# A change to a kernel

A Trainium2 kernel in Tile for eight cores. Each change is traced through the code before it is run; then its result is given, and at the end why.

## The inputs

From the reference program:

~~~python
kernel_name = 'mk_xattn_ffn_d1_seqx_r4_626ebd'
~~~

The reference program's inputs, by name, type and shape, before any split over the cores:

~~~text
x: bfloat16 [2, 512, 512]
ctx_512: bfloat16 [2, 1024, 128]
L0_xattn_Wq: bfloat16 [2048, 512]
L0_xattn_w_kc_q: bfloat16 [16, 128, 384]
L0_xattn_w_kc_kv: bfloat16 [16, 128, 128]
L0_xattn_W_qr: bfloat16 [16, 384, 64]
L0_xattn_W_kr: bfloat16 [16, 128, 64]
L0_xattn_Wo: bfloat16 [512, 2048]
L0_ffn_gate_w: bfloat16 [2048, 512]
L0_ffn_gate_b: bfloat16 [2048]
L0_ffn_val_w: bfloat16 [2048, 512]
L0_ffn_val_b: bfloat16 [2048]
L0_ffn_out_w: bfloat16 [512, 2048]
L0_ffn_out_b: bfloat16 [512]
~~~

## The kernel

This version passes the check below. Parts that the changes do not touch are left out, as marked.

~~~python
import ml_dtypes
import numpy as np
import concourse.bass as bass
import concourse.tile as tile
from concourse import mybir
from concourse.libnrt import PhysicalAddress, logical_to_physical_core_id
from concourse.kernels.custom_comms.operand import get_peer_info
BF = mybir.dt.bfloat16
F8 = mybir.dt.float8e4
F32 = mybir.dt.float32
OP = mybir.AluOpType
AF = mybir.ActivationFunctionType
AX = mybir.AxisListType
ET = mybir.EngineType
HS = ("core_b", "hbm")
ALL = ("core_a", "core_b", "hbm")
ZLO = 1e-20
ZHI = 1e30
GE = (ET.PE, ET.DVE, ET.Activation, ET.Pool, ET.SP)
MAGIC = 12582912.0
GROUP = [list(range(8))]
def input_shard_spec():
# ... lines 23 to 35 left out
def _q_tables():
    inv = (1.0 / 10000.0 ** (np.arange(0, 384, 2, dtype=np.float32) / np.float32(384))).astype(np.float32)
    f = np.arange(512, dtype=np.float32)[:, None] * inv[None, :]
    sin = np.repeat(np.sin(f), 2, axis=-1).T
    cos = np.repeat(np.cos(f), 2, axis=-1).T
    sp = np.concatenate([sin[192:], -sin[:192]], axis=0)
    t = np.stack([cos.reshape(3, 128, 512), sp.reshape(3, 128, 512)])
    return np.ascontiguousarray(t.transpose(2, 1, 0, 3)).astype(ml_dtypes.bfloat16)
def _kv_tables():
    inv = (1.0 / 10000.0 ** (np.arange(0, 128, 2, dtype=np.float32) / np.float32(128))).astype(np.float32)
    f = np.arange(1024, dtype=np.float32)[:, None] * inv[None, :]
    sin = np.repeat(np.sin(f), 2, axis=-1)
    cos = np.repeat(np.cos(f), 2, axis=-1)
    sg = np.concatenate([-sin[:, :64], sin[:, 64:]], axis=1)
    t = np.stack([cos, sg]).reshape(2, 128, 8, 128)
    return np.ascontiguousarray(t.transpose(1, 0, 2, 3)).astype(ml_dtypes.bfloat16)
def _route(arm, r):
    lg = arm.logical - arm.logical % 8 + r
    pa = PhysicalAddress.from_phys(logical_to_physical_core_id(lg, arm.node_id_4), node_id=arm.node_id_4)
    return get_peer_info(arm.pa, pa)
def _some_engines(mask, n, start):
    bits = [i for i in range(16) if mask >> i & 1]
    return sum(1 << bits[(start + k) % len(bits)] for k in range(n))
def kernel(tc: tile.TileContext, ins: dict, outs: list) -> None:
    nc = tc.nc
    V, A, T, G, SP = nc.vector, nc.scalar, nc.tensor, nc.gpsimd, nc.sync
# ... lines 62 to 65 left out
    with (
        tc.tile_pool(name="w", bufs=1) as W,
        tc.tile_pool(name="work", bufs=2) as K,
        tc.tile_pool(name="ptp", bufs=4) as PTP,
        tc.tile_pool(name="ps_s", bufs=3, space=bass.MemoryType.PSUM) as PS,
        tc.tile_pool(name="ps_a", bufs=1, space=bass.MemoryType.PSUM) as PA,
        tc.tile_pool(name="ps_c", bufs=3, space=bass.MemoryType.PSUM) as PC,
        tc.manual_schedule(engines={ET.PE, ET.DVE, ET.Activation, ET.SP, ET.Pool}),
    ):
        xt = W.tile([128, 4, 512], BF, name="xt", tag="e6")
        xr = ins["x"][0, :, :].rearrange("(t p) d -> p t d", p=128)
        ident = W.tile([128, 128], BF, name="ident")
        wq = W.tile([128, 4, 512], BF, name="wq", tag="e7")
        wqs = ins["L0_xattn_Wq"][:, :].rearrange("(h p) d -> p h d", p=128)
        wqr = W.tile([128, 4, 3, 64], BF, name="wqr")
        wkr = W.tile([128, 4, 64], BF, name="wkr")
        wkcq = W.tile([128, 4, 384], BF, name="wkcq", tag="e9")
        wkcqs = ins["L0_xattn_w_kc_q"][:, :, :].rearrange("h k q -> k h q")
        ctx = W.tile([128, 8, 128], BF, name="ctx")
        kvtab = W.tile([128, 2, 8, 128], BF, name="kvtab_s", tag="e8")
        qtab = W.tile([128, 3, 2, 512], BF, name="qtab_s", tag="e1")
        SP.dma_start(out=xt[:, 0, :], in_=xr[:, 0, :])
        A.dma_start(out=xt[:, 1, :], in_=xr[:, 1, :])
        SP.dma_start(out=wq[:, 0, :], in_=wqs[:, 0, :])
        A.dma_start(out=ident[:], in_=ident_d[:])
        SP.dma_start(out=xt[:, 2, :], in_=xr[:, 2, :])
        A.dma_start(out=xt[:, 3, :], in_=xr[:, 3, :])
# ... lines 93 to 101 left out
        wgv = W.tile([128, 2, 2, 512], BF, name="wgv", tag="e2")
        for i, n in enumerate(("L0_ffn_gate_w", "L0_ffn_val_w")):
            SP.dma_start(out=wgv[:, i, :, :], in_=ins[n][:, :].rearrange("(j p) d -> p j d", p=128))
        wout = W.tile([128, 4, 256], BF, name="wout")
        SP.dma_start(out=wout[:], in_=ins["L0_ffn_out_w"][:, :].rearrange("(o p) h -> p o h", p=128))
        wkv = W.tile([128, 4, 128], BF, name="wkv")
        SP.dma_start(out=wkv[:], in_=ins["L0_xattn_w_kc_kv"][:, :, :].rearrange("h k d -> k h d"))
        wo = W.tile([128, 4, 512], BF, name="wo")
# ... lines 110 to 112 left out
        xown = W.tile([128, 512], BF, name="xown")
        SP.dma_start(out=xown[:], in_=ins["x"][0, bass.ds(grp * 128, 128), :])
        gbr = W.tile([2, 2048], BF, name="gbr")
        vb = W.tile([128, 2048], BF, name="vb")
        ob = W.tile([128, 512], BF, name="ob")
# ... lines 118 to 120 left out
        negh = W.tile([128, 4], F32, name="negh")
        V.memset(negh[:], -0.5)
        onesf = W.tile([128, 128], F32, name="onesf")
        V.memset(onesf[:], 1.0)
        c128 = W.tile([128, 1], F32, name="c128")
        V.memset(c128[:], 128.0 / 127.0)
        wz = W.tile([128, 512], BF, name="wz")
        V.memset(wz[:], 0.0)
        kvr = W.tile([128, 8, 136], BF, name="kvr")
        G.memset(kvr[:, :, 128:129], 1.0)
        dum = W.tile([128, 1], F32, name="dum")
        A.activation(out=dum[:], in_=negh[:, 0:1], func=AF.Exp)
        def psc(dt=F32):
            return PC.tile([128, 512] if dt == F32 else [128, 1024], dt, tag="c", name="psc")
        def warm(n, m=512, pool=None):
            if pool is None:
                wp = PA.tile([128, 512], F32, tag="av", name="wp")
            else:
                wp = PS.tile([128, 512], F32, tag="sc", name="wp")
            for _ in range(n):
                T.matmul(wp[:, 0:m], lhsT=wz[:, 0:128], rhs=wz[:, 0:m], start=True, stop=True)
        def a4(ap, a=4):
            return ap.rearrange("p (a b) -> p a b", a=a)
        def ecopy(eng, dst, srct):
            if eng is A:
                A.copy(out=dst, in_=srct)
            else:
                V.tensor_copy(out=dst, in_=srct)
        wqc = W.tile([128, 4, 512], BF, name="wqc", tag="e5")
        wqm = W.tile([128, 4], F32, name="wqm")
        wqT = W.tile([128, 4, 512], BF, name="wqT")
        wqrT = W.tile([128, 2, 448], BF, name="wqrT")
        wkrT = W.tile([128, 2, 128], BF, name="wkrT")
        wfold = W.tile([128, 4, 6, 128], BF, name="wfold")
        woT = W.tile([128, 4, 512], BF, name="woT")
        vo = W.tile([128, 2052], BF, name="vo")
        wom = W.tile([128, 4], F32, name="wom")
        wob = W.tile([128, 4], BF, name="wob")
        starts = [0, 128, 256, 192, 320, 64]
        def wq_tr(h, eng=None):
            pt = psc(BF)
            for d in range(4):
                T.transpose(pt[:, d * 128 : (d + 1) * 128], wqc[:, h, d * 128 : (d + 1) * 128], ident[:])
            if eng is V:
                V.tensor_copy(out=wqT[:, :, h * 128 : (h + 1) * 128], in_=a4(pt[:, 0:512]))
            else:
                A.copy(out=wqT[:, :, h * 128 : (h + 1) * 128], in_=a4(pt[:, 0:512]))
        def rope_tr(p, eng):
            pt = psc(BF)
            for c in range(3):
                for j in range(2):
                    T.transpose(
                        pt[64 * j : 64 * j + 64, c * 128 : (c + 1) * 128], wqr[:, 2 * p + j, c, :], ident[:]
                    )
            T.transpose(
                pt[:, 384:512], wkr[:, 2 * p : 2 * p + 2, :].rearrange("p h r -> p (h r)"), ident[:]
            )
            ecopy(eng, wqrT[:, p, 0:384].rearrange("p (a c) -> p c a", c=3), a4(pt[:, 0:384], 3))
            ecopy(eng, wkrT[:, p, :], pt[:, 384:512])
            V.tensor_copy(out=wqrT[:, p, 384:448], in_=wqrT[:, p, 0:64])
        def fold(h, eng):
            lo = 64 * (h % 2)
            for part in range(2):
                pf = psc()
                for c in range(3):
                    s0 = starts[part * 3 + c]
                    T.matmul(
                        pf[:, c * 128 : (c + 1) * 128],
                        lhsT=wqrT[lo : lo + 64, h // 2, s0 : s0 + 128],
                        rhs=wkrT[lo : lo + 64, h // 2, :], start=True, stop=True,
                    )
                dst = wfold[:, h, part * 3 : part * 3 + 3, :]
                if eng is A:
                    A.copy(out=dst, in_=a4(pf[:, 0:384], 3))
                else:
                    V.tensor_copy(out=dst, in_=a4(pf[:, 0:384], 3))
        def vo_tr(h):
            pt = psc(BF)
            for o in range(4):
                T.transpose(pt[:, o * 128 : (o + 1) * 128], wo[:, o, h * 128 : (h + 1) * 128], ident[:])
            hs = slice(h, h + 1)
            A.activation(out=woT[:, h, :], in_=pt[:, 0:512], func=AF.Identity, accum_out=wom[:, hs])
            V.tensor_scalar(out=wob[:, hs], in0=wom[:, hs], scalar1=1.0 / 512, scalar2=None, op0=OP.mult)
            V.tensor_scalar(out=wom[:, hs], in0=wom[:, hs], scalar1=-1.0 / 512, scalar2=None, op0=OP.mult)
            V.tensor_scalar(out=woT[:, h, :], in0=woT[:, h, :], scalar1=wom[:, hs], scalar2=None, op0=OP.add)
        def vo_mm(h, eng):
            pf = psc()
            T.matmul(pf[:], lhsT=wkv[:, h, :], rhs=woT[:, h, :], start=True, stop=True)
            ecopy(eng, vo[:, h * 512 : (h + 1) * 512], pf[:])
        def vo_mean():
            pf = psc()
            for h in range(4):
                T.matmul(pf[:, h : h + 1], lhsT=wkv[:, h, :], rhs=wob[:, h : h + 1], start=True, stop=True)
            V.tensor_copy(out=vo[:, 2048:2052], in_=pf[:, 0:4])
        mvx = W.tile([128, 2], F32, name="mvx")
        ones2 = W.tile([2, 512], BF, name="ones2")
        nmT = W.tile([2, 128], BF, name="nmT")
        nm2 = W.tile([128, 2], BF, name="nm2")
        def x_stat():
            st = K.tile([128, 6], F32, name="st")
            V.bn_stats(out=st[:], in_=xown[:])
            V.bn_aggr(out=mvx[:], in_=st[:])
            V.tensor_scalar(out=nm2[:, 0:1], in0=mvx[:, 0:1], scalar1=-1.0, scalar2=None, op0=OP.mult)
            V.scalar_tensor_tensor(
                out=nm2[:, 1:2], in0=mvx[:, 0:1], scalar=-1.0, in1=nm2[:, 0:1], op0=OP.mult, op1=OP.subtract
            )
        def fall_zero():
            for f in range(2):
                G.memset(fall[f][:], 0.0)
        def x_row():
            pn = psc(BF)
            T.transpose(pn[0:2, 0:128], nm2[:], ident[:])
            V.tensor_copy(out=nmT[:], in_=pn[0:2, 0:128])
        lnT = W.tile([128, 4, 512], BF, name="lnT", tag="f1")
        qpT = W.tile([128, 4, 512], BF, name="qpT")
        st_q = {}
        def qhk(h):
            pq = psc()
            for d in range(4):
                T.matmul(
                    pq[:], lhsT=wqT[:, d, h * 128 : (h + 1) * 128], rhs=lnT[:, d, :], start=d == 0, stop=d == 3
                )
            qT = K.tile([128, 512], BF, name="qT")
            A.copy(out=qT[:], in_=pq[:])
            st_q["qT"] = qT
            st_q["u"] = K.tile([128, 3, 2, 512], BF, name="u")
        def qbig(h, c):
            pb = psc()
            T.matmul(pb[:], lhsT=wkcq[:, h, c * 128 : (c + 1) * 128], rhs=st_q["qT"][:], start=True, stop=True)
            qb = K.tile([128, 512], BF, name="qb", tag="qT" if c == 2 else "qb")
            A.copy(out=qb[:], in_=pb[:])
            for k in range(2):
                V.tensor_tensor(out=st_q["u"][:, c, k, :], in0=qb[:], in1=qtab[:, c, k, :], op=OP.mult)
        def qrot(h, cs):
            if 0 in cs:
                st_q["pq2"] = psc()
            pq2 = st_q["pq2"]
            for c in cs:
                for k in range(2):
                    T.matmul(
                        pq2[:], lhsT=wfold[:, h, k * 3 + c, :], rhs=st_q["u"][:, c, k, :],
                        start=k + c == 0, stop=k + c == 3,
                    )
            if 2 in cs:
                V.tensor_tensor(out=qpT[:, h, :], in0=pq2[:], in1=rbc[:], op=OP.mult)
        mv = W.tile([128, 4, 2], F32, name="mv")
        ve = W.tile([128, 4], F32, name="ve")
        rstd = W.tile([128, 4], F32, name="rstd")
        rbc = W.tile([128, 512], F32, name="rbc")
        def ln_stats(t):
            st = K.tile([128, 6], F32, name="st")
            V.bn_stats(out=st[:], in_=xt[:, t, :])
            V.bn_aggr(out=mv[:, t, :], in_=st[:])
        def ln_rstd():
            V.tensor_scalar(out=ve[:], in0=mv[:, :, 1], scalar1=1e-5, scalar2=None, op0=OP.add)
            G.tensor_tensor(out=rstd[:], in0=ve[:], in1=negh[:], op=OP.pow)
        rhl = W.tile([128, 2, 4], BF, name="rhl")
        def ln_split():
            V.tensor_copy(out=rhl[:, 0, :], in_=rstd[:])
            V.tensor_tensor(out=rhl[:, 1, :], in0=rstd[:], in1=rhl[:, 0, :], op=OP.subtract)
        def ln_bcast():
            pr = psc()
            for t in range(4):
                for k in range(2):
                    T.matmul(
                        pr[:, t * 128 : (t + 1) * 128], lhsT=rhl[:, k, t : t + 1].broadcast_to([128, 128]),
                        rhs=ident[:], start=k == 0, stop=k == 1,
                    )
            A.copy(out=rbc[:], in_=pr[:])
        def x_tr(t):
            pt = psc(BF)
            for d in range(4):
                T.transpose(pt[:, d * 128 : (d + 1) * 128], xt[:, t, d * 128 : (d + 1) * 128], ident[:])
            A.copy(out=lnT[:, :, t * 128 : (t + 1) * 128], in_=a4(pt[:, 0:512]))
        pq0 = PS.tile([128, 512], F32, tag="sc", name="pq0")
        def qhk0(t):
            for d in range(4):
                T.matmul(
                    pq0[:, t * 128 : (t + 1) * 128], lhsT=wqT[:, d, 0:128], rhs=lnT[:, d, t * 128 : (t + 1) * 128],
                    start=d == 0, stop=d == 3,
                )
        ln_stats(0)
        ln_stats(1)
        stw = K.tile([128, 6], F32, name="st")
        mvw = W.tile([128, 2], F32, name="mvw")
        V.bn_stats(out=stw[:], in_=wq[:, 0, :])
        V.bn_aggr(out=mvw[:], in_=stw[:])
        V.tensor_scalar(out=wqc[:, 0, :], in0=wq[:, 0, :], scalar1=mvw[:, 0:1], scalar2=None, op0=OP.subtract)
# ... lines 309 to 311 left out
        kt = W.tile([128, 8, 128], BF, name="kt")
        kc = W.tile([128, 8, 128], BF, name="kc")
        G.tensor_tensor(out=kt[:, :, 0:64], in0=ctx[:, :, 64:128], in1=kvtab[:, 1, :, 0:64], op=OP.mult)
        fall = [W.tile([128, 8, 256], BF, name="fall%d" % f) for f in range(2)]
        warm(6)
        x_tr(0)
        x_tr(1)
        warm(1)
        x_tr(2)
        wq_tr(0)
        x_tr(3)
        warm(1)
        for t in range(4):
            qhk0(t)
        st_q["qT"] = K.tile([128, 512], BF, name="qT")
        st_q["u"] = K.tile([128, 3, 2, 512], BF, name="u")
        A.copy(out=st_q["qT"][:], in_=pq0[:])
        V.tensor_tensor(out=kt[:, :, 64:128], in0=ctx[:, :, 0:64], in1=kvtab[:, 1, :, 64:128], op=OP.mult)
        V.tensor_tensor(out=kc[:], in0=ctx[:], in1=kvtab[:, 0, :, :], op=OP.mult)
        ln_split()
        rope_tr(0, A)
        warm(1)
        V.tensor_tensor(out=kvr[:, :, 0:128], in0=kc[:], in1=kt[:], op=OP.add)
        kvrT = W.tile([128, 1024], BF, name="kvrT")
# ... lines 336 to 339 left out
        pk = PS.tile([128, 1024], BF, tag="sc", name="pk")
        for b in range(8):
            T.transpose(pk[:, b * 128 : (b + 1) * 128], kvr[:, b, 0:128], ident[:])
        A.copy(out=kvrT[:, 0:512], in_=pk[:, 0:512])
        ln_bcast()
        qrot(0, (0, 1))
        qrot(0, (2,))
        A.copy(out=kvrT[:, 512:1024], in_=pk[:, 512:1024])
        rope_tr(1, A)
        def wq_center(h):
            junk = K.tile([128, 1024], BF, name="junk", tag="ka")
            A.activation(out=junk[:, 0:512], in_=wq[:, h, :], func=AF.Identity, accum_out=wqm[:, h : h + 1])
            eng = V if h == 1 else G
            eng.tensor_scalar(
                out=wqm[:, h : h + 1], in0=wqm[:, h : h + 1], scalar1=1.0 / 512, scalar2=None, op0=OP.mult
            )
            eng.tensor_scalar(
                out=wqc[:, h, :], in0=wq[:, h, :], scalar1=wqm[:, h : h + 1], scalar2=None, op0=OP.subtract
            )
        wq_center(1)
        G.memset(ones2[:], 1.0)
        wsrc = (wgv[:, 0, :, :], wgv[:, 1, :, :], wout[:, :, :])
        asum = W.tile([128, 3], F32, name="asum")
        hp = W.tile([128, 3], F32, name="hp")
        hn = W.tile([128, 3], F32, name="hn")
        gsc = W.tile([128, 3], F32, name="gsc")
        wgvT = W.tile([128, 2, 4, 256], BF, name="wgvT")
        woutT = W.tile([128, 2, 512], BF, name="woutT")
        wgvA = [W.tile([128, 8, 4, 256], BF, name="wgvA%d" % i) for i in range(2)]
        woutA = W.tile([128, 8, 2, 512], BF, name="woutA")
        def gam_sum(i, eng):
            if eng is A:
                junk = K.tile([128, 1024], BF, name="junk", tag="ka")
                A.activation(
                    out=junk[:], in_=wsrc[i].rearrange("p a b -> p (a b)"), func=AF.Abs,
                    accum_out=asum[:, i : i + 1],
                )
                return
            V.tensor_reduce(
                out=asum[:, i : i + 1], in_=wsrc[i].rearrange("p a b -> p (a b)"), axis=AX.X, op=OP.add,
                apply_absolute_value=True,
            )
        gall = W.tile([16, 8, 3], F32, name="gall")
        def gam_send():
            pg = psc()
            T.matmul(pg[0:16, 0:3], lhsT=onesf[:, 0:16], rhs=asum[:], start=True, stop=True)
            gs = W.tile([16, 3], F32, name="gs")
            V.tensor_copy(out=gs[:], in_=pg[0:16, 0:3])
            with tc.collective(replica_groups=GROUP, shared_outs=[gall[:]], sems=1) as cc:
                inc = cc.remote_dma_broadcast_einops(
                    gall[:], gs[:], remote_sem=cc.sems[0], repeat="R p f -> S p R f"
                )
                cc.wait_inc(cc.sems[0], inc, acquire=[gall[:]])
        def gam_get():
            pg2 = psc()
            T.matmul(
                pg2[:, 0:24], lhsT=onesf[0:16, :], rhs=gall[:].rearrange("p a b -> p (a b)"), start=True, stop=True
            )
            gam = W.tile([128, 3], F32, name="gam")
            V.tensor_reduce(out=gam[:], in_=pg2[:, 0:24].rearrange("p (r f) -> p f r", f=3), axis=AX.X, op=OP.add)
            V.tensor_scalar(
                out=gam[:], in0=gam[:], scalar1=1.0 / (16 * 2048 * 512), scalar2=1e-5, op0=OP.mult, op1=OP.max
            )
            V.tensor_scalar(out=hp[:], in0=gam[:], scalar1=0.5, scalar2=None, op0=OP.mult)
            V.tensor_scalar(out=hn[:], in0=gam[:], scalar1=-0.5, scalar2=None, op0=OP.mult)
            V.tensor_scalar(out=gsc[:], in0=gam[:], scalar1=1.0 / 127.0, scalar2=None, op0=OP.mult)
        st_w = {}
        def tern_q(i):
            sf = wsrc[i].rearrange("p a b -> p (a b)")
            lo = K.tile([128, 1024], BF, name="tlo", tag="ka")
            hi = K.tile([128, 1024], BF, name="thi", tag="kc")
            qw = K.tile([128, 1024], BF, name="qw", tag="kb")
            V.tensor_scalar(out=lo[:], in0=sf, scalar1=hn[:, i : i + 1], scalar2=None, op0=OP.is_lt)
            V.tensor_scalar(out=hi[:], in0=sf, scalar1=hp[:, i : i + 1], scalar2=None, op0=OP.is_gt)
            V.tensor_tensor(out=qw[:], in0=hi[:], in1=lo[:], op=OP.subtract)
            st_w[i] = qw
        def tern_t(i, eng):
            qw = st_w[i]
            pt = psc(BF)
            if i < 2:
                for d in range(4):
                    for j in range(2):
                        T.transpose(
                            pt[:, d * 256 + j * 128 : d * 256 + (j + 1) * 128],
                            qw[:, j * 512 + d * 128 : j * 512 + (d + 1) * 128], ident[:],
                        )
                ecopy(eng, wgvT[:, i, :, :].rearrange("p a b -> p (a b)"), pt[:])
            else:
                for j in range(2):
                    for o in range(4):
                        T.transpose(
                            pt[:, j * 512 + o * 128 : j * 512 + (o + 1) * 128],
                            qw[:, o * 256 + j * 128 : o * 256 + (j + 1) * 128], ident[:],
                        )
                st_w["pt2"] = pt
        def tern_e2():
            V.tensor_copy(out=woutT[:].rearrange("p a b -> p (a b)"), in_=st_w["pt2"][:])
        ctxA = W.tile([128, 4, 3, 128], BF, name="ctxA")
        ctxB = W.tile([128, 512], BF, name="ctxB")
        zA = W.tile([128, 3, 4], F32, name="zA")
        st_a = {}
        def S(h, lb):
            sc = PS.tile([128, 512], F32, tag="sc", name="sc")
            T.matmul(sc[:], lhsT=kvrT[:, lb * 128 : (lb + 1) * 128], rhs=qpT[:, h, :], start=True, stop=True)
            pe = PTP.tile([128, 512], BF, name="pe")
            A.activation(out=pe[:], in_=sc[:], func=AF.Exp)
            st_a[lb] = pe
        def AV(h, lb):
            if lb == 0:
                st_a["av"] = PA.tile([128, 4, 256], F32, tag="av", name="av")
            av = st_a["av"]
            for sb in range(4):
                T.matmul(
                    av[:, sb, 0:129], lhsT=st_a[lb][:, sb * 128 : (sb + 1) * 128], rhs=kvr[:, lb, 0:129],
                    start=lb == 0 and sb % 2 == 0, stop=lb == 7 and sb % 2 == 1,
                )
        def norm(h):
            av = st_a["av"]
            rz = K.tile([128, 4], F32, name="rz")
            V.reciprocal(out=rz[:], in_=av[:, :, 128])
            if h == 3:
                guard(av[:, :, 128], 4, "b")
            cn = K.tile([128, 4, 128], BF, name="cn")
            for f in range(2) if h == 3 else [slice(0, 4)]:
                fs = slice(2 * f, 2 * f + 2) if h == 3 else f
                n = 2 if h == 3 else 4
                V.tensor_tensor(
                    out=cn[:, fs, :], in0=av[:, fs, 0:128],
                    in1=rz[:, fs].unsqueeze(2).broadcast_to([128, n, 128]), op=OP.mult,
                )
            if h < 3:
                V.tensor_copy(out=zA[:, h, :], in_=av[:, :, 128])
            st_a["cn"] = cn
        def cn_tr(h):
            pt = psc(BF)
            for sb in range(4):
                T.transpose(pt[:, sb * 128 : (sb + 1) * 128], st_a["cn"][:, sb, :], ident[:])
            V.tensor_copy(out=ctxA[:, :, h, :], in_=a4(pt[:, 0:512]))
        def run(fs):
            for f in fs:
                f[0](*f[1:])
        rcA = W.tile([128, 4, 3, 128], BF, name="rcA")
        rcB = W.tile([128, 4, 128], BF, name="rcB")
# ... lines 483 to 485 left out
        w1v = wgvA[1][:].rearrange("p r b c -> p r (b c)")
        wov = woutA[:].rearrange("p r a b -> p r (a b)")
        def open_group():
            voA.extend(W.tile([128, 2052], BF, name="voA%d" % g, tag=t) for g, t in enumerate(("e6", "e7", "e5", "e8")))
            st_c["cm"] = tc.collective(
                replica_groups=GROUP, shared_outs=[rcA[:], rcB[:], w0v, w1v, wov] + [v[:] for v in voA], sems=10, stream="p"
            )
            st_c["cc"] = st_c["cm"].__enter__()
        def group_send(i, srcf, dstf, local=False):
            cc = st_c["cc"]
            for arm in tc.SwitchCoreId([ET.Pool], n=128):
                r = arm.logical % 8
                base = r - r % 4
                trs = []
                for j in range(4):
                    if local and j == r % 4:
                        continue
                    pi = _route(arm, base + j)
                    n = 5 if local else 4
                    trs.append(
                        bass.RemoteDMATransfer(
                            dma_engine_mask=_some_engines(pi.peer_dma_mask, n, n * ((j - r - 1) % 4)),
                            srcs=[srcf(j)],
                            dsts=[bass.Dst(dstf(r % 4), rid=pi.peer_routing_id, pnc=pi.peer_pid,
                                           write_sem=cc.sems[i].sem)],
                        )
                    )
                cc.remote_dma_fused(trs, local_sem=cc.sems[6 + i])
                if local:
                    G.tensor_copy(out=dstf(r % 4), in_=srcf(r % 4))
        def wcast(i, dst, srct):
            cc = st_c["cc"]
            cc.remote_dma_broadcast_einops(
                dst, srct, remote_sem=cc.sems[3 + i], repeat="R p f -> S p R f",
                local_sem=cc.sems[9] if i == 0 else None,
            )
        def w_send(i):
            wcast(i, (w0v, w1v)[i], wgvT[:, i, :, :].rearrange("p b c -> p (b c)"))
        def vo_send():
            open_group()
            group_send(
                0, lambda j: vo[:], lambda g: voA[g][:], True
            )
        zst = {}
        def guard(z, n, tag):
            c1 = W.tile([128, n], F32, name="zc1" + tag)
            c2 = W.tile([128, n], F32, name="zc2" + tag)
            zcn = W.tile([128, 1], F32, name="zcn" + tag)
            V.tensor_scalar(out=c1[:], in0=z, scalar1=ZLO, scalar2=None, op0=OP.is_ge)
            V.scalar_tensor_tensor(
                out=c2[:], in0=z, scalar=ZHI, in1=c1[:], op0=OP.is_le, op1=OP.mult, accum_out=zcn[:]
            )
            zst[tag] = zcn
        def flag(tag, eng):
            pz = PC.tile([128, 512], F32, tag="c", name="pz")
            T.matmul(pz[0:1, 0:1], lhsT=zst[tag][:], rhs=onesf[:, 0:1], start=True, stop=True)
            zi = W.tile([1, 1], mybir.dt.int32, name="zi" + tag)
            ecopy(eng, zi[:], pz[0:1, 0:1])
            zst[tag] = zi
        def fallback(off, qs, dst, pp):
            def fps(dt=F32):
                return pp[0].tile([128, 512] if dt == F32 else [128, 1024], dt, tag=pp[1], name="fps")
            m2 = K.tile([128, 2], F32, name="m2")
            nm = K.tile([128, 1], F32, name="nm")
            for f in range(2):
                sc = fps()
                T.matmul(sc[:], lhsT=qs, rhs=kvrT[:, 512 * f : 512 * f + 512], start=True, stop=True)
                V.tensor_reduce(out=m2[:, f : f + 1], in_=sc[:], axis=AX.X, op=OP.max)
            V.tensor_reduce(out=nm[:], in_=m2[:], axis=AX.X, op=OP.max)
            V.tensor_scalar(out=nm[:], in0=nm[:], scalar1=-1.0, scalar2=None, op0=OP.mult)
            pf = K.tile([128, 1024], BF, name="pf", tag="u")
            for f in range(2):
                sc = fps()
                T.matmul(sc[:], lhsT=qs, rhs=kvrT[:, 512 * f : 512 * f + 512], start=True, stop=True)
                A.activation(out=pf[:, 512 * f : 512 * f + 512], in_=sc[:], func=AF.Exp, bias=nm[:])
            pT = fps(BF)
            for lb in range(8):
                T.transpose(pT[:, lb * 128 : (lb + 1) * 128], pf[:, lb * 128 : (lb + 1) * 128], ident[:])
            pfT = K.tile([128, 1024], BF, name="pfT", tag="u")
            V.tensor_copy(out=pfT[:], in_=pT[:])
# ... lines 566 to 571 left out
            rzf = K.tile([128, 1], F32, name="rzf")
            V.reciprocal(out=rzf[:], in_=avf[:, 128:129])
            cnf = K.tile([128, 128], BF, name="cnf")
            V.tensor_scalar(out=cnf[:], in0=avf[:, 0:128], scalar1=rzf[:], scalar2=None, op0=OP.mult)
            pc = fps(BF)
            T.transpose(pc[:, 0:128], cnf[:], ident[:])
            V.tensor_copy(out=dst, in_=pc[:, 0:128])
        def redo(tag, full, hs):
            good = nc.values_load(zst[tag][0:1, 0:1], engines=GE, min_val=0, max_val=full)
            with tc.If(good < full):
                with tc.For_i(0, 4, 1) as it:
                    off = it * 128
                    for h in hs:
                        if h == 3:
                            dst = ctxB[:, bass.ds(off, 128)]
                        else:
                            dst = ctxA[:].rearrange("p a b c -> p (a b c)")[:, bass.ds(it * 384 + h * 128, 128)]
                        fallback(off, qpT[:, h, bass.ds(off, 128)], dst, (PS, "sc") if tag == "b" else (PC, "c"))
        def guard_a():
            guard(zA[:].rearrange("p a b -> p (a b)"), 12, "a")
        def send_a():
            redo("a", 1536, (0, 1, 2))
            group_send(
                1, lambda j: ctxA[:, j, :, :].rearrange("p a b -> p (a b)"),
                lambda g: rcA[:, g, :, :].rearrange("p a b -> p (a b)"),
            )
        fills = {
            0: {2: [(wq_tr, 1, V), (wq_center, 2), (gam_sum, 0, V), (gam_sum, 1, V)],
                3: [(fold, 1, V), (gam_sum, 2, A)], 8: [(x_stat,)], 9: [(wq_tr, 2), (gam_send,), (vo_tr, 0), (fall_zero,)]},
            1: {2: [(fold, 2, V), (wq_center, 3)], 3: [(vo_mm, 0, V), (vo_tr, 1)], 4: [(vo_tr, 2)], 5: [(vo_mm, 1, A)],
                6: [(vo_tr, 3)], 7: [(vo_mm, 2, V), (wq_tr, 3)],
                8: [(x_row,), (vo_mm, 3, V), (vo_mean,), (vo_send,)], 9: [(gam_get,)]},
            2: {2: [(fold, 3, V), (tern_q, 0)], 5: [(tern_t, 0, V), (w_send, 0)]},
            3: {2: [(guard_a,)], 3: [(flag, "a", V)], 4: [(send_a,), (tern_q, 1)], 6: [(tern_q, 2)], 8: [(tern_t, 1, A)]},
        }
        for h in range(4):
            def fill(k):
                run(fills[h].get(k, []))
            more = h < 3
            for lb in range(3):
                S(h, lb)
            if 0 < h < 3:
                qhk(h + 1)
            if h == 3:
                cn_tr(2)
            fill(2)
            AV(h, 0)
            S(h, 3)
            if h == 0:
                qhk(1)
            fill(3)
            if 0 < h < 3:
                qbig(h + 1, 0)
            AV(h, 1)
            S(h, 4)
            fill(4)
            if more:
                qbig(h + 1, min(h, 1))
            AV(h, 2)
# ... lines 631 to 633 left out
            fill(5)
            if more:
                qbig(h + 1, 1 + min(h, 1))
            AV(h, 3)
            S(h, 6)
            fill(6)
            if h == 0:
                qbig(1, 2)
            elif more:
                qrot(h + 1, (0,))
            AV(h, 4)
            S(h, 7)
            fill(7)
            if more:
                qrot(h + 1, (0, 1) if h == 0 else (1,))
            AV(h, 5)
            if more:
                qrot(h + 1, (2,))
            fill(8)
            AV(h, 6)
            fill(9)
            AV(h, 7)
            norm(h)
        gbb = W.tile([128, 1024], BF, name="gbb", tag="e9")
        SP.dma_start(out=gbb[:], in_=ins["L0_ffn_gate_b"][0:1024].unsqueeze(0).partition_broadcast(128))
        xs = [psc(), psc()]
        for f in range(2):
            T.matmul(xs[f][:, 0:256], lhsT=ident[:], rhs=xown[:, 256 * f : 256 * f + 256], start=True, stop=False)
            T.matmul(xs[f][:, 0:256], lhsT=nmT[:], rhs=ones2[:, 0:256], start=False, stop=False)
        flag("b", A)
        tern_t(2, V)
        def xs_mm(g, h):
            for f in range(2):
                T.matmul(
                    xs[f][:, 0:256], lhsT=rcA[:, g, h, :] if h < 3 else rcB[:, g, :],
                    rhs=voA[g][:, h * 512 + 256 * f : h * 512 + 256 * f + 256],
                    start=False, stop=g == 3 and h == 3,
                )
        def xm_mm(g, h):
            T.matmul(
                pmn[:, 0:1], lhsT=rcA[:, g, h, :] if h < 3 else rcB[:, g, :],
                rhs=voA[g][:, 2048 + h : 2049 + h], start=g + h == 0, stop=g == 3 and h == 3,
            )
        cc = st_c["cc"]
        cc.wait_inc(cc.sems[0], 15, acquire=[v[:] for v in voA])
        cc.wait_inc(cc.sems[1], 16, acquire=[rcA[:]])
        for f in range(2):
            pt = PS.tile([128, 1024], BF, tag="sc", name="pt3")
            for k in range(2):
                T.transpose(pt[:, k * 128 : (k + 1) * 128], st_a["cn"][:, 2 * f + k, :], ident[:])
            ecopy(A, ctxB[:, 256 * f : 256 * f + 256], pt[:, 0:256])
        redo("b", 512, (3,))
        group_send(2, lambda j: ctxB[:, j * 128 : (j + 1) * 128], lambda g: rcB[:, g, :])
        w_send(1)
        for g in range(4):
            for h in range(3):
                xs_mm(g, h)
        tern_e2()
        wcast(2, wov, woutT[:].rearrange("p a b -> p (a b)"))
        cc.wait_inc(cc.sems[2], 16, acquire=[rcB[:]])
        for g in range(4):
            xs_mm(g, 3)
        A.activation(out=dum[:], in_=negh[:, 0:1], func=AF.Silu)
        ve2 = W.tile([128, 1], F32, name="ve2")
        rs2 = W.tile([128, 1], F32, name="rs2")
        sqj = K.tile([128, 512], BF, name="sqj", tag="qb")
        v2h = W.tile([128, 2], F32, name="v2h")
        mxh = W.tile([128, 2], F32, name="mxh")
        for f in range(2):
            A.activation(
                out=sqj[:, 256 * f : 256 * f + 256], in_=xs[f][:, 0:256], func=AF.Square, scale=512.0**-0.5,
                accum_out=v2h[:, f : f + 1],
            )
            V.tensor_reduce(
                out=mxh[:, 1 - f : 2 - f], in_=xs[1 - f][:, 0:256], axis=AX.X, op=OP.max, apply_absolute_value=True
            )
        mx = W.tile([128, 1], F32, name="mx")
        V.tensor_scalar(
            out=mx[:], in0=mxh[:, 0:1], scalar1=mxh[:, 1:2], scalar2=1e-5 * 1e-5**0.5, op0=OP.max, op1=OP.max
        )
        imx = W.tile([128, 1], F32, name="imx")
        V.reciprocal(out=imx[:], in_=mx[:])
        warm(3)
        pmn = PS.tile([128, 512], F32, tag="sc", name="pmn")
        for g in range(4):
            for h in range(4):
                xm_mm(g, h)
        warm(5)
        xq = W.tile([128, 512], BF, name="xq")
        xq1 = W.tile([128, 512], F32, name="xq1", tag="e4")
        xqT = W.tile([128, 4, 128], BF, name="xqT")
        xb = W.tile([128, 512], F32, name="xb", tag="e8")
        sls = [slice(0, 256), slice(256, 512)]
        A.activation(
            out=xq1[:, sls[1]], in_=xs[1][:, 0:256], func=AF.Relu, scale=imx[:], bias=c128[:]
        )
        V.tensor_scalar(
            out=xq1[:, sls[0]], in0=xs[0][:, 0:256], scalar1=imx[:], scalar2=127.0, op0=OP.mult, op1=OP.mult
        )
        V.tensor_scalar(
            out=xq1[:, sls[0]], in0=xq1[:, sls[0]], scalar1=127.0, scalar2=MAGIC, op0=OP.min, op1=OP.add
        )
        V.tensor_scalar(
            out=xq[:, sls[0]], in0=xq1[:, sls[0]], scalar1=MAGIC - 128.0, scalar2=MAGIC, op0=OP.max, op1=OP.subtract
        )
        V.tensor_scalar(
            out=xq1[:, sls[1]], in0=xq1[:, sls[1]], scalar1=127.0, scalar2=255.0, op0=OP.mult, op1=OP.min
        )
        V.tensor_scalar(
            out=xq[:, sls[1]], in0=xq1[:, sls[1]], scalar1=MAGIC, scalar2=MAGIC + 128.0, op0=OP.add, op1=OP.subtract
        )
        ptx = [PS.tile([128, 1024], BF, tag="sc", name="ptx") for _ in range(2)]
        for f in range(2):
            for d in range(2):
                T.transpose(
                    ptx[f][:, d * 128 : (d + 1) * 128], xq[:, f * 256 + d * 128 : f * 256 + (d + 1) * 128], ident[:]
                )
            ecopy((A, V)[f], xqT[:, 2 * f : 2 * f + 2, :].rearrange("p a b -> p (a b)"), ptx[f][:, 0:256])
            if f == 0:
                warm(1, 256)
        V.scalar_tensor_tensor(
            out=ve2[:], in0=v2h[:, 0:1], scalar=1e-5, in1=v2h[:, 1:2], op0=OP.add, op1=OP.add
        )
        G.tensor_tensor(out=rs2[:], in0=ve2[:], in1=negh[:, 0:1], op=OP.pow)
        gx = W.tile([128, 1], F32, name="gx")
        V.tensor_scalar(out=gx[:], in0=mx[:], scalar1=rs2[:], scalar2=1e-5, op0=OP.mult, op1=OP.max)
        sgv = W.tile([128, 2], F32, name="sgv")
        V.tensor_scalar(out=sgv[:], in0=gsc[:, 0:2], scalar1=gx[:], scalar2=None, op0=OP.mult)
        isg = W.tile([128, 1], F32, name="isg")
        V.reciprocal(out=isg[:], in_=sgv[:, 0:1])
        hl = W.tile([128, 2], BF, name="hl")
        V.tensor_copy(out=hl[:, 0:1], in_=isg[:])
        V.tensor_tensor(out=hl[:, 1:2], in0=isg[:], in1=hl[:, 0:1], op=OP.subtract)
        hlT = W.tile([2, 128], BF, name="hlT")
        hh = W.tile([128, 4, 512], F32, name="hh", tag="e1")
        hm = W.tile([128, 6], F32, name="hm")
        V.memset(hm[:, 5:6], 1e-5)
        hf = hh[:].rearrange("p a b -> p (a b)")
        x3 = W.tile([128, 512], F32, name="x3", tag="e4")
        mt = W.tile([128, 1], F32, name="mt")
        V.tensor_tensor(out=mt[:], in0=pmn[:, 0:1], in1=mvx[:, 0:1], op=OP.add)
        for f in range(2):
            A.activation(out=x3[:, sls[f]], in_=xs[f][:, 0:256], func=AF.Identity, bias=mt[:])
        G.tensor_tensor(out=xb[:], in0=x3[:], in1=ob[:], op=OP.add)
        cc.wait_inc(cc.sems[6], 15, acquire_for_writing=[vo[:]], block_collective=True)
        cc.wait_inc(cc.sems[7], 16, acquire_for_writing=[ctxA[:]], block_collective=True)
        cc.wait_inc(cc.sems[8], 16, acquire_for_writing=[ctxB[:]], block_collective=True)
        cc.wait_inc(
            cc.sems[9], nc.gpsimd.remote_dma_broadcast_local_sem_inc,
            acquire_for_writing=[wgvT[:, 0, :, :].rearrange("p b c -> p (b c)")], block_collective=True,
        )
        cc.wait_inc(cc.sems[3], 16, acquire=[w0v])
        cc.wait_inc(cc.sems[4], 16, acquire=[w1v])
        cc.wait_inc(cc.sems[5], 16, acquire=[wov])
        st_c["cm"].__exit__(None, None, None)
        chunks = ((0, 512), (512, 512), (1024, 512), (1536, 256), (1792, 256))
        def hmax(c):
            c0, w = chunks[c]
            V.tensor_reduce(
                out=hm[:, c : c + 1], in_=hf[:, c0 : c0 + w], axis=AX.X, op=OP.max, apply_absolute_value=True
            )
        def bias_row():
            ph = psc(BF)
            T.transpose(ph[0:2, 0:128], hl[:], ident[:])
            V.tensor_copy(out=hlT[:], in_=ph[0:2, 0:128])
        def wsl(c, i, d):
            c0, w = chunks[c]
            if w == 512:
                return wgvA[i][:, 2 * c : 2 * c + 2, d, :]
            return wgvA[i][:, c0 // 256, d, :]
        gas, vas = {}, {}
        def gate_mm(c, ds=(0, 1, 2, 3)):
            c0, w = chunks[c]
            if 0 in ds:
                gas[c] = PS.tile([128, 512], F32, tag="sc", name="ga")
            for d in ds:
                T.matmul(
                    gas[c][:, 0:w], lhsT=xqT[:, d, :], rhs=wsl(c, 0, d), start=d == 0, stop=d == 3 and c < 2
                )
            if c >= 2:
                T.matmul(gas[c][:, 0:w], lhsT=hlT[:], rhs=gbr[:, c0 : c0 + w], start=False, stop=True)
        def val_mm(c):
            c0, w = chunks[c]
            vas[c] = psc()
            for d in range(4):
                T.matmul(vas[c][:, 0:w], lhsT=xqT[:, d, :], rhs=wsl(c, 1, d), start=d == 0, stop=d == 3)
        g2s, v1s = {}, {}
        def gate_ev(c):
            c0, w = chunks[c]
            cs = slice(c0, c0 + w)
            g2s[c] = K.tile([128, 512], F32, name="g2", tag="kb")
            if c < 2:
                g1 = K.tile([128, 512], F32, name="g1", tag="ka")
                V.scalar_tensor_tensor(
                    out=g1[:], in0=gas[c][:], scalar=sgv[:, 0:1], in1=gbb[:, cs], op0=OP.mult, op1=OP.add
                )
                A.activation(out=g2s[c][:], in_=g1[:], func=AF.Silu)
            else:
                A.activation(out=g2s[c][:, 0:w], in_=gas[c][:, 0:w], func=AF.Silu, scale=sgv[:, 0:1])
        def val_ev(c):
            c0, w = chunks[c]
            cs = slice(c0, c0 + w)
            v1s[c] = K.tile([128, 512], F32, name="v1", tag="kc")
            if c == 1:
                A.activation(out=v1s[c][:], in_=vas[c][:], func=AF.Identity, scale=sgv[:, 1:2])
                G.tensor_tensor(out=v1s[c][:], in0=v1s[c][:], in1=vb[:, cs], op=OP.add)
            else:
                V.scalar_tensor_tensor(
                    out=v1s[c][:, 0:w], in0=vas[c][:, 0:w], scalar=sgv[:, 1:2], in1=vb[:, cs], op0=OP.mult, op1=OP.add
                )
        def hprod(c):
            c0, w = chunks[c]
            V.tensor_tensor(out=hf[:, c0 : c0 + w], in0=g2s[c][:, 0:w], in1=v1s[c][:, 0:w], op=OP.mult)
# ... lines 847 to 877 left out
        mh = W.tile([128, 1], F32, name="mh")
        V.tensor_reduce(out=mh[:], in_=hm[:], axis=AX.X, op=OP.max)
        imh = W.tile([128, 1], F32, name="imh")
        V.reciprocal(out=imh[:], in_=mh[:])
        warm(17)
        hqT = W.tile([128, 16, 128], BF, name="hqT", tag="f1")
        po = [PA.tile([128, 512], F32, tag="av", name="po2a"), PS.tile([128, 512], F32, tag="sc", name="po2b")]
        q1 = [K.tile([128, 512], F32, name="q1", tag=("ka", "kb", "kb", "kc")[c]) for c in range(4)]
        hq = [K.tile([128, 512], BF, name="hq", tag=("qT", "qT", "qb", "qb")[c]) for c in range(4)]
        pts = {}
        def q_r(c):
            A.activation(out=q1[c][:], in_=hh[:, c, :], func=AF.Relu, scale=imh[:], bias=c128[:])
# ... lines 890 to 903 left out
        def q_v1(c):
            V.tensor_scalar(out=q1[c][:], in0=q1[c][:], scalar1=127.0, scalar2=255.0, op0=OP.mult, op1=OP.min)
        def q_v2(c):
            V.tensor_scalar(
                out=hq[c][:], in0=q1[c][:], scalar1=MAGIC, scalar2=MAGIC + 128.0, op0=OP.add, op1=OP.subtract
            )
        def q_t0(f):
            pts[0] = psc(BF)
            for j in range(2):
                T.transpose(
                    pts[0][:, j * 128 : (j + 1) * 128], hq[0][:, 256 * f + j * 128 : 256 * f + (j + 1) * 128], ident[:]
                )
            ecopy((V, A)[f], hqT[:, 2 * f : 2 * f + 2, :].rearrange("p a b -> p (a b)"), pts[0][:, 0:256])
        def q_t(c):
            pts[c] = psc(BF)
            for j in range(4):
                T.transpose(pts[c][:, j * 128 : (j + 1) * 128], hq[c][:, j * 128 : (j + 1) * 128], ident[:])
        def q_e(c, eng):
            dst = hqT[:, 4 * c : 4 * c + 4, :].rearrange("p a b -> p (a b)")
            if eng is A:
                A.copy(out=dst, in_=pts[c][:, 0:512])
            else:
                V.tensor_copy(out=dst, in_=pts[c][:, 0:512])
        def q_mm(ks, f):
            for k in ks:
                T.matmul(
                    po[f][:, 0:256], lhsT=hqT[:, k, :], rhs=woutA[:, k // 2, k % 2, 256 * f : 256 * f + 256],
                    start=k == 0, stop=k == 15,
                )
# ... lines 933 to 960 left out
        so = W.tile([128, 1], F32, name="so")
        V.tensor_scalar(out=so[:], in0=mh[:], scalar1=gsc[:, 2:3], scalar2=None, op0=OP.mult)
        fin = W.tile([128, 2, 256], BF, name="fin")
# ... lines 964 to 984 left out
        for f in range(2):
            (SP if f == 0 else A).dma_start(out=oview[:, :, 256 * f : 256 * f + 256], in_=fall[f][:])
~~~

## The check

Each version is built for the chip and then run in the instruction-level simulator with its race detector on. The run must end, and the outputs must be finite and agree with the reference within bounds. A version can fail by a data race, a semaphore race, a deadlock, NaN or inf, wrong values, a read of memory that it has not written, or a refusal by the build. The simulator fills memory that was never written with NaN and refuses most reads of bytes that still belong to an earlier tile. Tile gives a tile its slot at its first write; tiles of one tag take their slots in the order in which the code first writes them, while other ready work may be reordered; a deadlock over slots is found when the kernel is built. The race detector takes semaphore waits and drains, with what follows from them, as order. Queue order serves between TensorE's matmuls and transposes, except in the row-tile case below; on another engine it does not order a compute instruction's write after an earlier compute instruction's read, whatever the distance. It also counts as data races, when nothing orders them, two engines on one PSUM bank and 32-partition quadrant, reads included; two matmuls from different row tiles of one tiling mode into one bank and quadrant; and two Pool instructions in which different Q7 cores both read or both write the same 16 partitions, the cores being counted from each operand's start partition. A wait on an engine's compute instruction covers its earlier compute instructions. Most reads of SBUF or PSUM bytes last written under another tensor's name are refused, padding included.

## Change 1, to the kernel above

~~~diff
--- before.py
+++ after.py
@@ -415,7 +415,7 @@
             st_w[i] = qw
         def tern_t(i, eng):
             qw = st_w[i]
-            pt = psc(BF)
+            pt = psc(BF) if i < 2 else PA.tile([128, 1024], BF, tag="av", name="pt2")
             if i < 2:
                 for d in range(4):
                     for j in range(2):
@@ -432,8 +432,8 @@
                             qw[:, o * 256 + j * 128 : o * 256 + (j + 1) * 128], ident[:],
                         )
                 st_w["pt2"] = pt
-        def tern_e2():
-            V.tensor_copy(out=woutT[:].rearrange("p a b -> p (a b)"), in_=st_w["pt2"][:])
+        def tern_e2(j):
+            A.copy(out=woutT[:, j, :], in_=st_w["pt2"][:, 512 * j : 512 * j + 512])
         ctxA = W.tile([128, 4, 3, 128], BF, name="ctxA")
         ctxB = W.tile([128, 512], BF, name="ctxB")
         zA = W.tile([128, 3, 4], F32, name="zA")
@@ -537,7 +537,7 @@
             )
             zst[tag] = zcn
         def flag(tag, eng):
-            pz = PC.tile([128, 512], F32, tag="c", name="pz")
+            pz = PS.tile([128, 512], F32, tag="sc", name="pz") if tag == "b" else psc()
             T.matmul(pz[0:1, 0:1], lhsT=zst[tag][:], rhs=onesf[:, 0:1], start=True, stop=True)
             zi = W.tile([1, 1], mybir.dt.int32, name="zi" + tag)
             ecopy(eng, zi[:], pz[0:1, 0:1])
@@ -595,6 +595,12 @@
                 1, lambda j: ctxA[:, j, :, :].rearrange("p a b -> p (a b)"),
                 lambda g: rcA[:, g, :, :].rearrange("p a b -> p (a b)"),
             )
+        xs = []
+        def xs_init():
+            xs.extend((psc(), psc()))
+            for f in range(2):
+                T.matmul(xs[f][:, 0:256], lhsT=ident[:], rhs=xown[:, 256 * f : 256 * f + 256], start=True, stop=False)
+                T.matmul(xs[f][:, 0:256], lhsT=nmT[:], rhs=ones2[:, 0:256], start=False, stop=False)
         fills = {
             0: {2: [(wq_tr, 1, V), (wq_center, 2), (gam_sum, 0, V), (gam_sum, 1, V)],
                 3: [(fold, 1, V), (gam_sum, 2, A)], 8: [(x_stat,)], 9: [(wq_tr, 2), (gam_send,), (vo_tr, 0), (fall_zero,)]},
@@ -602,7 +608,7 @@
                 6: [(vo_tr, 3)], 7: [(vo_mm, 2, V), (wq_tr, 3)],
                 8: [(x_row,), (vo_mm, 3, V), (vo_mean,), (vo_send,)], 9: [(gam_get,)]},
             2: {2: [(fold, 3, V), (tern_q, 0)], 5: [(tern_t, 0, V), (w_send, 0)]},
-            3: {2: [(guard_a,)], 3: [(flag, "a", V)], 4: [(send_a,), (tern_q, 1)], 6: [(tern_q, 2)], 8: [(tern_t, 1, A)]},
+            3: {2: [(guard_a,)], 3: [(xs_init,), (flag, "a", V)], 4: [(send_a,), (tern_q, 1)], 6: [(tern_q, 2)], 8: [(tern_t, 1, A)]},
         }
         for h in range(4):
             def fill(k):
@@ -656,12 +662,6 @@
             norm(h)
         gbb = W.tile([128, 1024], BF, name="gbb", tag="e9")
         SP.dma_start(out=gbb[:], in_=ins["L0_ffn_gate_b"][0:1024].unsqueeze(0).partition_broadcast(128))
-        xs = [psc(), psc()]
-        for f in range(2):
-            T.matmul(xs[f][:, 0:256], lhsT=ident[:], rhs=xown[:, 256 * f : 256 * f + 256], start=True, stop=False)
-            T.matmul(xs[f][:, 0:256], lhsT=nmT[:], rhs=ones2[:, 0:256], start=False, stop=False)
-        flag("b", A)
-        tern_t(2, V)
         def xs_mm(g, h):
             for f in range(2):
                 T.matmul(
@@ -677,19 +677,25 @@
         cc = st_c["cc"]
         cc.wait_inc(cc.sems[0], 15, acquire=[v[:] for v in voA])
         cc.wait_inc(cc.sems[1], 16, acquire=[rcA[:]])
-        for f in range(2):
+        order = [(g, h) for g in range(4) for h in range(3)]
+        def xs_next(n):
+            for _ in range(n):
+                xs_mm(*order.pop(0))
+        def ctx_tr(f):
             pt = PS.tile([128, 1024], BF, tag="sc", name="pt3")
             for k in range(2):
                 T.transpose(pt[:, k * 128 : (k + 1) * 128], st_a["cn"][:, 2 * f + k, :], ident[:])
             ecopy(A, ctxB[:, 256 * f : 256 * f + 256], pt[:, 0:256])
+        xs_next(2)
+        flag("b", A)
+        xs_next(1)
+        ctx_tr(0)
+        xs_next(1)
+        ctx_tr(1)
         redo("b", 512, (3,))
         group_send(2, lambda j: ctxB[:, j * 128 : (j + 1) * 128], lambda g: rcB[:, g, :])
         w_send(1)
-        for g in range(4):
-            for h in range(3):
-                xs_mm(g, h)
-        tern_e2()
-        wcast(2, wov, woutT[:].rearrange("p a b -> p (a b)"))
+        xs_next(8)
         cc.wait_inc(cc.sems[2], 16, acquire=[rcB[:]])
         for g in range(4):
             xs_mm(g, 3)
@@ -713,12 +719,12 @@
         )
         imx = W.tile([128, 1], F32, name="imx")
         V.reciprocal(out=imx[:], in_=mx[:])
-        warm(3)
+        tern_t(2, None)
         pmn = PS.tile([128, 512], F32, tag="sc", name="pmn")
         for g in range(4):
             for h in range(4):
                 xm_mm(g, h)
-        warm(5)
+        warm(5, pool=PS)
         xq = W.tile([128, 512], BF, name="xq")
         xq1 = W.tile([128, 512], F32, name="xq1", tag="e4")
         xqT = W.tile([128, 4, 128], BF, name="xqT")
@@ -750,11 +756,13 @@
                 )
             ecopy((A, V)[f], xqT[:, 2 * f : 2 * f + 2, :].rearrange("p a b -> p (a b)"), ptx[f][:, 0:256])
             if f == 0:
-                warm(1, 256)
+                tern_e2(0)
         V.scalar_tensor_tensor(
             out=ve2[:], in0=v2h[:, 0:1], scalar=1e-5, in1=v2h[:, 1:2], op0=OP.add, op1=OP.add
         )
         G.tensor_tensor(out=rs2[:], in0=ve2[:], in1=negh[:, 0:1], op=OP.pow)
+        tern_e2(1)
+        wcast(2, wov, woutT[:].rearrange("p a b -> p (a b)"))
         gx = W.tile([128, 1], F32, name="gx")
         V.tensor_scalar(out=gx[:], in0=mx[:], scalar1=rs2[:], scalar2=1e-5, op0=OP.mult, op1=OP.max)
         sgv = W.tile([128, 2], F32, name="sgv")
~~~

### Trace

1. Hunks in order.
- `tern_t`: for i=2 the tile moves from PC tag "c" to PA tag "av", [128,1024] BF, 2 KiB, one bank.
- `tern_e2(j)`: ScalarE copies one 512-column half of `pt2` into `woutT[:, j, :]`; before, VectorE copied it whole.
- `flag`: for "b" `pz` moves to PS "sc"; for "a" it is `psc()`.
- `xs_init`: the two `xs` banks and their four opening matmuls become a fill.
- `fills[3][3]`: `xs_init` runs before `flag "a"`.
- After the loop, the old `xs`, `flag("b")` and `tern_t(2)` go.
- Twelve `xs_mm` calls are spread around `flag("b")`, two `ctx_tr` and `redo("b")`; `tern_e2` and `wcast(2)` leave.
- `warm(3)` becomes `tern_t(2, None)`; `warm(5)` moves to PS.
- `warm(1, 256)` becomes `tern_e2(0)`; `tern_e2(1)` and `wcast(2)` follow the `rs2` power.

2. PSUM total. PS 3 banks, PA one slot of [128,4,256] F32 = 4 KiB = 2 banks, PC 3 banks: 8 in all. `pt2` at 2 KiB fits the existing 4 KiB slot, so no bank is added.

3. Names and operands. `xs = []` is made before `fills`; `xs_init` extends it, and `xs_mm` reads `xs[f]` from the same scope later. `tern_t(2, None)`: the i=2 branch ends with `st_w["pt2"] = pt` and never uses `eng`. The transposes go from BF `qw` into a BF PSUM tile in even contiguous 128-column runs, so every 2-byte pair is an aligned word. ScalarE reading BF from PSUM and writing SBUF is legal: the Trainium skill allows reads of any dtype.

4. Inputs of `xs_init` at h=3, fill 3. `xown` came by an early DMA. `nmT` is written by `x_row` in `fills[1][8]`, from `nm2` of `x_stat` in `fills[0][8]`. `ones2` is set by `G.memset(ones2[:], 1.0)` before the loop. All precede h=3 and carry tracked dependencies.

5. Do the PC slots suffice with `xs` holding two from here? At h=3, `cn_tr(2)` takes one and VectorE's `ctxA` copy frees it. The `xs` pair then takes two; any wait is on earlier copies. `flag("a", V)` uses the third, freed by the `zi` copy. `tern_t(1, A)` at fill 8 uses the third, freed by its ScalarE copy. `more` is false at h=3, so no `qbig` or `qrot` asks for a bank.

6. The tight place is `redo("a")`, whose `fallback` takes `(PC, "c")` with one slot left. The first `sc` is written by a matmul, read by `tensor_reduce` and freed; the second likewise. In the Exp loop each `sc` is freed by its activation, which needs only `nm` in SBUF. `pT` gets eight transposes and is freed by the `pfT` copy. `avf` is read by the reciprocal and by `cnf`, both in front of `pc`'s transpose; `pc` is freed by the copy to `dst`. Lines 566 to 571, where `avf` is allocated and accumulated, are left out. In the printed lines no tile is still needed when its successor is first written, so one slot serialises the path without a cycle. The next trip starts with that slot free.

7. Accumulation in `xs`. Each `xs[f]` has its own bank: `start=True` with `ident`, then `start=False` with `nmT`. Could another `first_mm` clear those bits during the longer wait? The zero region is one bank, and every other PC user sits in the third bank. `order` has 4*3 = 12 pairs, popped 2+1+1+8 = 12. The first is (0,0), the last (3,2); the `xs_mm(g, 3)` loop follows, with stop at g=3, h=3. The sum holds the same terms as before.

8. Early `xs_next(2)` reads `rcA` and `voA`. In front of it stand `cc.wait_inc(cc.sems[0], 15, acquire=[v[:] for v in voA])` and the `sems[1]` wait to 16 with `acquire=[rcA[:]]`. Does TensorE now stall across cores before `flag("b")`? Those increments come from the peers' `vo_send` and `send_a`, both issued within their loops and neither needing `rcB` or anything after this point. The wait ends on all cores.

9. `flag("b")` in PS. The `sc` tiles of `S(3, ...)` are freed by their Exp reads. `pz`, then `pt3` twice: three slots, each freed by a ScalarE copy. The `zcn` it reads is written by `guard` in `norm(3)`, and `redo` loads `zi` after ScalarE's `ecopy`. `fallback` for "b" then finds PS slots free.

10. PA: `av` of head 3 is last read by VectorE in `norm(3)` (`reciprocal`, `guard`, the products). `pt2` is first written later in `tern_t(2, None)`, on the slot's release. Its `qw` has tag "kb", two slots: `qw2` takes `qw0`'s after `tern_t(0)`. Does anything take it before the moved transposes? The next "kb" tile is `g2` in `gate_ev`, a function defined after `wcast(2)`, so the slot survives.

11. PA users while `pt2` lives: `warm(5, pool=PS)` no longer wants it and `warm(1, 256)` is gone. Printed later users, `warm(17)` and `po2a`, follow `tern_e2(1)`. The slot frees after ScalarE's second copy, which waits for TensorE's transposes and nothing on Pool.

12. PS at that point: `pmn` held until `mt`; `wp` has no reader and frees once its five matmuls end; `ptx[0]` takes the third slot. `ptx[1]` needs a fourth tile: it takes `wp`'s slot, or `ptx[0]`'s after its copy. TensorE's own order covers the write over `wp`. `pmn` stays untouched, so `mt` reads right values.

13. `tern_e2` values: transposes write `pt[:, j * 512 + o * 128 ...]`; the copy sends columns 512j to 512j+511 to `woutT[:, j, :]`, the same layout as the old flat copy. During both reads TensorE writes only `pmn`, `wp` and `ptx` banks, so there is no collision with `pt2`'s bank.

14. `wcast(2)` now comes after the `sems[2]` wait and after the Pool `pow`. Pool waits for ScalarE's `tern_e2(1)`; ScalarE's path there uses `xs`, `imx` and `ptx`, with no wait on later Pool work. `rs2` needs `ve2` from VectorE, ready earlier. Peers await `sems[5]` only at `cc.wait_inc(cc.sems[5], 16, acquire=[wov])`, after their own `wcast(2)` and before `__exit__`. No core needs another's `wcast(2)` in order to reach its own, and every wait value is unchanged.

15. `wcast(2)` passes no `local_sem`, since only i=0 has one. Could `woutT` be overwritten while being sent? Its only writers are the two halves of `tern_e2`, both before the send, and no printed tile shares its storage. No new semaphore user arises.

16. Weighing: the riskiest new access is the one-slot `fallback` beside the held `xs`, closed by `cnf` reading `avf` before `pc` is written. Next is `pt2` in the single PA slot, closed by `warm(5, pool=PS)` and the removal of `warm(1, 256)`. Left-out lines bear on `avf` and the later chunks. A pass is forecast.

Verdict before the run: it passes the check (chance of passing: 80 in 100).

### Result

The version deadlocked.

~~~text
concourse.bass_interp.DeadlockException: Deadlock detected!
Tile fps_1208 (needed by I-1193, BassTileConditionalBlock from kernel.py::581) is waiting for a slot of tag 'c' of pool 'ps_c' (bufs=3); only 2 of that tag's slots are held (by psc_1161, psc_1162), but this control-flow block can't start until as many are free as its body uses.
If the tiles on a line above must be live at the same time, raise bufs= for their tag or give some of them another tag.
Core 0, ins I-1338, BassTileSwitchBlock from kernel.py::496 deadlocked waiting for instruction I-1249, InstTensorCopy from kernel.py::578 to complete in instruction I-1338
Core 0, ins I-1338, BassTileSwitchBlock from kernel.py::496 deadlocked waiting for instruction I-1293, InstTensorCopy from kernel.py::578 to complete in instruction I-1338
Core 0, ins I-1338, BassTileSwitchBlock from kernel.py::496 deadlocked waiting for instruction I-1193, BassTileConditionalBlock from kernel.py::581 to start in instruction I-1338
Core 0, ins I-1470, InstTensorScalarPtr from kernel.py::412 deadlocked waiting for instruction I-1193, BassTileConditionalBlock from kernel.py::581 to start in instruction I-1470
Core 0, ins I-1471, InstTensorScalarPtr from kernel.py::413 deadlocked waiting for instruction I-1470, InstTensorScalarPtr from kernel.py::412 to start in instruction I-1471
Core 0, ins I-1472, InstTensorTensor from kernel.py::414 deadlocked waiting for instruction I-1471, InstTensorScalarPtr from kernel.py::413 to complete in instruction I-1472
Core 0, ins I-1472, InstTensorTensor from kernel.py::414 deadlocked waiting for instruction I-1470, InstTensorScalarPtr from kernel.py::412 to complete in instruction I-1472
Core 0, ins I-1473, InstMatmult from kernel.py::452 deadlocked waiting for instruction I-1193, BassTileConditionalBlock from kernel.py::581 to start in instruction I-1473
Core 0, ins I-1474, InstMatmult f
~~~

## Trying a fix

The message says that I-1193, the conditional block of `redo("a", ...)` at line 581, cannot start: its tile `fps_1208` asks for tag 'c' of `ps_c`, where two of three slots are held by `psc_1161` and `psc_1162`. Those are the `xs` pair. `fills[3][3]` runs `xs_init` before `send_a` in fill 4, and `xs` is read only after the loop. The block reserves the slots of its whole body, and `fallback` cycles through several `fps` tiles, so one free slot is too few; step 6 assumed slot-by-slot reuse. The switch I-1338 (line 496), `tern_q` (412 to 414) and the matmul (452) queue behind it; the list is cut. A repair must keep `xs` unopened until that block is past. Placing `xs_init` right behind `send_a` keeps it in the loop. `redo("b")` uses PS, where nothing is held long.

~~~diff
--- before.py
+++ after.py
@@ -609,5 +609,5 @@
                 8: [(x_row,), (vo_mm, 3, V), (vo_mean,), (vo_send,)], 9: [(gam_get,)]},
             2: {2: [(fold, 3, V), (tern_q, 0)], 5: [(tern_t, 0, V), (w_send, 0)]},
-            3: {2: [(guard_a,)], 3: [(xs_init,), (flag, "a", V)], 4: [(send_a,), (tern_q, 1)], 6: [(tern_q, 2)], 8: [(tern_t, 1, A)]},
+            3: {2: [(guard_a,)], 3: [(flag, "a", V)], 4: [(send_a,), (xs_init,), (tern_q, 1)], 6: [(tern_q, 2)], 8: [(tern_t, 1, A)]},
         }
         for h in range(4):
~~~

At `redo("a")` the tag 'c' tiles of `cn_tr(2)` and `flag("a", V)` are released by VectorE copies issued earlier, so all three slots can be free. `xs` then takes two, and `tern_t(1, A)` has the third. No tile or bank is added. The remaining risk is a fault that the deadlock hid, in the moved `pt2`, the PS tiles around `pmn` or the left-out lines; the printed users show none, so a pass is likely. Chance of passing: 86 in 100.

The patched version passed the check.

The pass confirms that the build can order `redo("a")` with `xs_init` behind `send_a`, and that the rest of the change holds in the simulator; the patched version was not run on a chip. The patch cures the fault. Keeping `xs` unopened until the block is past is one repair and not, as the try says, the only kind: the message also names another tag for some of the tiles. The patch gives up only the place of the four opening `xs` matmuls in front of the block; they stay inside the loop. How many slots the body needs was not shown.

## Why change 1 failed

The rule, stated by the message, is that a control-flow block "can't start until as many are free as its body uses". It concerns the slots of the whole body, whatever order its tiles would take them in. In the kernel before the change, `xs = [psc(), psc()]` came after the loop, past `send_a`, so no `xs` slot was held when `redo("a", 1536, (0, 1, 2))` was ordered.

On a chip. The build stops while the instructions are being ordered, so no program exists and nothing reaches a chip.

The trace in hindsight. Step 6 went wrong. It named the right place, `redo("a")` with one "c" slot left, but concluded "one slot serialises the path without a cycle". That holds for straight-line code; a `tc.If` block is scheduled as one unit. Step 5 counted only the straight-line users and left the block to step 6, and step 16 used step 6's closure as its main support.

The printed order showed the rest: `xs` stays live until the `x3` activations, and these follow matmuls that read `rcA` and `rcB`, filled by sends placed after that block.

Step 8 was wrong that `send_a` needs nothing after this point: its `redo` block needs slots that `xs` gives up only later. It also took `cc.wait_inc` for a wait in front of `xs_next(2)`; the call only declares the count, and the later reads of `rcA` and `voA` wait for it. Step 14 repeats this misreading for `sems[2]` and `sems[5]`: the later reads of `rcB` and `wov` do the waiting.

To carry over. When a change makes long-lived tiles live across a control-flow block such as `tc.If`, count the slots of the tag that the whole body uses against those still free at the block's start, not tile by tile inside it.
